# Setup phase reworked: LoRA code staging moved into the `cd` buffer, with the start-up order of all five engines rearranged around it

A Trainium2 kernel in raw Bass, reviewed for correctness before it was run.

## The reference

~~~python
import numpy as np
import jax
import jax.numpy as jnp
def _softmax(x, axis=-1):
    return jax.nn.softmax(x, axis=axis)
def _gelu(x):
    return jax.nn.gelu(x, approximate=True)
def _silu(x):
    return jax.nn.silu(x)
def _sigmoid(x):
    return jax.nn.sigmoid(x)
def _layernorm(x, axis=-1, eps=1e-05):
    m = jnp.mean(x, axis=axis, keepdims=True)
    v = jnp.var(x, axis=axis, keepdims=True)
    return (x - m) / jnp.sqrt(v + eps)
def _scatter_add(tgt, idx, src, axis=0):
    return tgt.at[idx].add(src)
def _segment_sum(src, seg, n):
    return jax.ops.segment_sum(src, seg, n)
kernel_name = 'mk_prb_d1_jaxref_r4_582514'
def setup_inputs(seed: int=0):
    np.random.seed(seed)
    _w = jnp.asarray
    def _L0_attn_setup():
        import jax, jax.numpy as jnp
        import numpy as np
        HEAD = 64
        def wkv6(r, k, v, w, u):
            B, T, C = r.shape
            N = C // HEAD
            shp = lambda a: a.reshape(B, T, N, HEAD).transpose(1, 0, 2, 3)
            rT, kT, vT = (shp(r), shp(k), shp(v))
            dT = jnp.exp(shp(w))
            uu = u[None]
            def step(S, inp):
                rt, kt, vt, dt = inp
                kv = vt[..., :, None] * kt[..., None, :]
                yt = jnp.einsum('bnj,bnij->bni', rt, S + uu[..., None, :] * kv)
                S = S * dt[..., None, :] + kv
                return (S, yt)
            S0 = jnp.zeros((B, N, HEAD, HEAD), r.dtype)
            _, ys = jax.lax.scan(step, S0, (rT, kT, vT, dT))
            return ys.transpose(1, 0, 2, 3).reshape(B, T, C)
        key = jax.random.key(seed)
        B, T, C = (2, 256, 256)
        N = C // HEAD
        depth, layer_id = (24, 12)
        r01 = layer_id / (depth - 1)
        r1a0 = 1.0 - layer_id / depth
        ddd = np.arange(C, dtype=np.float64) / C
        miu_x = (1.0 - ddd ** (0.6 * r1a0 ** 0.9)).reshape(1, 1, C).astype(np.float32)
        lam = np.stack([1.0 - ddd ** (0.9 * r1a0), 1.0 - ddd ** (0.9 * r1a0) - 0.4 * r01, 1.0 - ddd ** (0.4 * r1a0) - 0.6 * r01, 1.0 - ddd ** (0.2 * r1a0), 1.0 - ddd ** (0.2 * r1a0)]).reshape(5, 1, 1, C).astype(np.float32)
        n = np.arange(C, dtype=np.float64)
        td_miu = (-6.0 + 5.5 * (n / (C - 1)) ** (0.85 + 1.0 * r01 ** 0.5)).reshape(1, 1, C).astype(np.float32)
        zigzag = ((n + 1) % 3 - 1) * 0.1
        u = (r01 * (2.5 - n / (C - 1)) + zigzag).reshape(N, HEAD).astype(np.float32)
        ks = jax.random.split(key, 12)
        unif = lambda k, shape, s: jax.random.uniform(k, shape, jnp.float32, -s, s)
        x = jax.random.normal(ks[0], (B, T, C), jnp.float32)
        return {'x': x, 'miu_x': jnp.asarray(miu_x), 'lam': jnp.asarray(lam), 'A': unif(ks[1], (C, 160), 0.01), 'Bp': unif(ks[2], (5, 32, C), 0.01), 'td_miu': jnp.asarray(td_miu), 'tdA': unif(ks[3], (C, 64), 0.01), 'tdB': unif(ks[4], (64, C), 0.01), 'u': jnp.asarray(u), 'Wk': unif(ks[5], (C, C), 0.05 / C ** 0.5), 'Wv': unif(ks[6], (C, C), 0.5 / C ** 0.5), 'Wr': unif(ks[7], (C, C), 0.5 / C ** 0.5), 'Wo': unif(ks[8], (C, C), 0.5 / C ** 0.5), 'Wg1': unif(ks[9], (C, 160), 0.01), 'Wg2': unif(ks[10], (160, C), 0.01), 'gamma': jnp.ones((C,), jnp.float32), 'beta': jnp.zeros((C,), jnp.float32)}
    _L0_attn_in = _L0_attn_setup()
    def _L0_ffn_setup():
        import jax, jax.numpy as jnp
        import numpy as np
        B, S, D, H, E = (4, 512, 256, 512, 8)
        key = jax.random.key(seed)
        ks = jax.random.split(key, 8)
        scale = 0.02
        return {'x': jax.random.normal(ks[0], (B, S, D), dtype=jnp.float32), 'Wr': jax.random.normal(ks[1], (D, E), dtype=jnp.float32) * scale, 'br': jnp.zeros((E,), dtype=jnp.float32), 'W1': jax.random.normal(ks[2], (E, D, H), dtype=jnp.float32) * scale, 'b1': jnp.zeros((E, H), dtype=jnp.float32), 'W2': jax.random.normal(ks[3], (E, H, D), dtype=jnp.float32) * scale, 'b2': jnp.zeros((E, D), dtype=jnp.float32)}
    _L0_ffn_in = _L0_ffn_setup()
    _d = {'L0_attn_x': _L0_attn_in['x'], 'L0_attn_miu_x': _L0_attn_in['miu_x'], 'L0_attn_lam': _L0_attn_in['lam'], 'L0_attn_A': _L0_attn_in['A'], 'L0_attn_Bp': _L0_attn_in['Bp'], 'L0_attn_td_miu': _L0_attn_in['td_miu'], 'L0_attn_tdA': _L0_attn_in['tdA'], 'L0_attn_tdB': _L0_attn_in['tdB'], 'L0_attn_u': _L0_attn_in['u'], 'L0_attn_Wk': _L0_attn_in['Wk'], 'L0_attn_Wv': _L0_attn_in['Wv'], 'L0_attn_Wr': _L0_attn_in['Wr'], 'L0_attn_Wo': _L0_attn_in['Wo'], 'L0_attn_Wg1': _L0_attn_in['Wg1'], 'L0_attn_Wg2': _L0_attn_in['Wg2'], 'L0_attn_gamma': _L0_attn_in['gamma'], 'L0_attn_beta': _L0_attn_in['beta'], 'L0_ffn_Wr': _L0_ffn_in['Wr'], 'L0_ffn_br': _L0_ffn_in['br'], 'L0_ffn_W1': _L0_ffn_in['W1'], 'L0_ffn_b1': _L0_ffn_in['b1'], 'L0_ffn_W2': _L0_ffn_in['W2'], 'L0_ffn_b2': _L0_ffn_in['b2']}
    _x0 = _d['L0_attn_x']
    _d['L0_attn_x'] = jax.random.normal(jax.random.fold_in(jax.random.key(seed), 1), (4, 1024, 256), dtype=_x0.dtype)
    del _x0
    return _d
def reference(L0_attn_x, L0_attn_miu_x, L0_attn_lam, L0_attn_A, L0_attn_Bp, L0_attn_td_miu, L0_attn_tdA, L0_attn_tdB, L0_attn_u, L0_attn_Wk, L0_attn_Wv, L0_attn_Wr, L0_attn_Wo, L0_attn_Wg1, L0_attn_Wg2, L0_attn_gamma, L0_attn_beta, L0_ffn_Wr, L0_ffn_br, L0_ffn_W1, L0_ffn_b1, L0_ffn_W2, L0_ffn_b2):
    def _L0_attn_ref(x, miu_x, lam, A, Bp, td_miu, tdA, tdB, u, Wk, Wv, Wr, Wo, Wg1, Wg2, gamma, beta):
        import jax, jax.numpy as jnp
        import numpy as np
        HEAD = 64
        def wkv6(r, k, v, w, u):
            B, T, C = r.shape
            N = C // HEAD
            shp = lambda a: a.reshape(B, T, N, HEAD).transpose(1, 0, 2, 3)
            rT, kT, vT = (shp(r), shp(k), shp(v))
            dT = jnp.exp(shp(w))
            uu = u[None]
            def step(S, inp):
                rt, kt, vt, dt = inp
                kv = vt[..., :, None] * kt[..., None, :]
                yt = jnp.einsum('bnj,bnij->bni', rt, S + uu[..., None, :] * kv)
                S = S * dt[..., None, :] + kv
                return (S, yt)
            S0 = jnp.zeros((B, N, HEAD, HEAD), r.dtype)
            _, ys = jax.lax.scan(step, S0, (rT, kT, vT, dT))
            return ys.transpose(1, 0, 2, 3).reshape(B, T, C)
        B, T, C = x.shape
        N = C // HEAD
        x_last = jnp.concatenate([jnp.zeros_like(x[:, :1]), x[:, :-1]], axis=1)
        b_a = x_last - x
        xx = x + b_a * miu_x
        h = jnp.tanh(xx @ A).reshape(5, B * T, 32)
        miu = jnp.einsum('smk,skc->smc', h, Bp).reshape(5, B, T, C) + lam
        x5 = x[None] + b_a[None] * miu
        w_in, k_in, v_in, r_in, g_in = (x5[0], x5[1], x5[2], x5[3], x5[4])
        w = td_miu + jnp.tanh(w_in @ tdA) @ tdB
        k = k_in @ Wk.T * jnp.exp(jnp.minimum(w, 0.0))
        v = v_in @ Wv.T
        r = r_in @ Wr.T
        g = jnp.tanh(g_in @ Wg1) @ Wg2
        y = wkv6(r, k, v, w, u)
        yh = y.reshape(B, T, N, HEAD)
        mean = yh.mean(-1, keepdims=True)
        var = yh.var(-1, keepdims=True)
        yn = (yh - mean) / jnp.sqrt(var + 1e-05 * N)
        yn = yn.reshape(B, T, C) * gamma + beta
        return yn * g @ Wo.T
    def _L0_ffn_ref(x, Wr, br, W1, b1, W2, b2):
        import jax, jax.numpy as jnp
        import numpy as np
        B, S, D, H, E = (4, 512, 256, 512, 8)
        d = x.shape[-1]
        tokens = x.reshape(-1, d)
        logits = tokens @ Wr + br
        probs = jax.nn.softmax(logits, axis=-1)
        expert = jnp.argmax(probs, axis=-1)
        max_prob = jnp.take_along_axis(probs, expert[:, None], axis=-1)
        h = jax.nn.relu(jnp.einsum('td,edh->teh', tokens, W1) + b1[None])
        y = jnp.einsum('teh,ehd->ted', h, W2) + b2[None]
        out = jnp.take_along_axis(y, expert[:, None, None], axis=1)[:, 0, :]
        return (out * max_prob).reshape(x.shape)
    x = L0_attn_x
    xn = _layernorm(x, axis=-1)
    x = x + _L0_attn_ref(xn, L0_attn_miu_x, L0_attn_lam, L0_attn_A, L0_attn_Bp, L0_attn_td_miu, L0_attn_tdA, L0_attn_tdB, L0_attn_u, L0_attn_Wk, L0_attn_Wv, L0_attn_Wr, L0_attn_Wo, L0_attn_Wg1, L0_attn_Wg2, L0_attn_gamma, L0_attn_beta) + _L0_ffn_ref(xn, L0_ffn_Wr, L0_ffn_br, L0_ffn_W1, L0_ffn_b1, L0_ffn_W2, L0_ffn_b2)
    return x
_drawn_inputs = setup_inputs
def setup_inputs(seed=0):
    import zlib
    import numpy as np
    out = dict(_drawn_inputs(seed))
    spreads = {'L0_attn_gamma': (1.0, 0.6),
     'L0_attn_beta': (0.0, 0.8),
     'L0_ffn_br': (0.0, 0.34),
     'L0_ffn_b1': (0.0, 0.8),
     'L0_ffn_b2': (0.0, 0.393)}
    factors = {'L0_attn_miu_x': 8.0,
     'L0_attn_lam': 8.0,
     'L0_attn_A': 8.0,
     'L0_attn_Bp': 8.0,
     'L0_attn_td_miu': 8.0,
     'L0_attn_tdA': 8.0,
     'L0_attn_tdB': 8.0,
     'L0_attn_u': 8.0,
     'L0_attn_Wk': 8.0,
     'L0_attn_Wv': 8.0,
     'L0_attn_Wr': 8.0,
     'L0_attn_Wo': 8.0,
     'L0_attn_Wg1': 8.0,
     'L0_attn_Wg2': 8.0,
     'L0_ffn_W1': 3.218}
    for name, (base, spread) in spreads.items():
        noise = np.random.default_rng([zlib.crc32(name.encode()), seed]).standard_normal(out[name].shape)
        drawn = base * np.exp(spread * noise) if base else spread * noise
        out[name] = jnp.asarray(drawn.astype(out[name].dtype))
    for name, factor in factors.items():
        out[name] = (out[name] * factor).astype(out[name].dtype)
    return out
~~~

## The kernel before

This version failed with a data race:

~~~text
RaceCondition: Single-core race (core 0)
READ(cdh_d) without proper synchronization with prior op WRITE(cdh_d) that updates s_ch1 to 80, but this READ only waited on s_ch1 >= 64. Both are SDMA packets (numbered per (queue, engine) ring, over the whole run, in the order their producers registered them): prior is packets on HWDGE queue of SP (qSPDynamicHW) engines 0,1,2,3,4,5,6,7,8,9,10,11,12,13,14,15 (#59 on engine 0); current is packets on HWDGE queue of SP (qSPDynamicHW) engines 0,1,2,3,4,5,6,7,8,9,10,11,12,13,14,15 (#67 on engine 0): same ring (engine 0), but no packet from #59 up to (not including) #67 carries DMB, and a bit on th [cut]
Prior Instruction I-12531 :  SP DMACopy wait:S[s_hi]>=4 out=[dt.float32@cdh_d_set+7680:[[20480, 32], [1, 640]]] in=[dt.float32@S_set:[[1024, 32], [1, 640]]] queue=qSPDynamicHW mode=Copy oob_is_err=True cce_op=AluOpType.bypass single_packet=False ant_dge_precooked=True  update:S[s_ch1]+=16
Current Instruction I-12542 :  SP DMACopy wait:S[s_cl0]>=128 out=[dt.float32@cd_set:[[2560, 32], [128, 10], [1, 128]]] in=[dt.float32@cdh_d_set:[[4096, 160], [1024, 2], [1, 128]]] queue=qSPDynamicHW mode=Copy oob_is_err=True cce_op=AluOpType.bypass single_packet=False ant_dge_precooked=False  update:S[s_cr0]+=16
~~~

Parts that the change does not touch are left out, as marked.

~~~python
from contextlib import ExitStack
import numpy as np
import concourse.bass as bass
from concourse import mybir
F32 = mybir.dt.float32
F32R = mybir.dt.float32r
I32 = mybir.dt.int32
U32 = mybir.dt.uint32
ALU = mybir.AluOpType
ACT = mybir.ActivationFunctionType
AX = mybir.AxisListType
P = 128
NB, T, C = 4, 1024, 256
TOK = NB * T
CC = C // P
HEAD = 64
H2 = P // HEAD
NT = TOK // P
NCH = T // P
HID, E = 512, 8
HC = HID // P
LORA, NS = 32, 5
GR = NS * LORA
TDR = 64
GROUPS = CC * H2
EPS_LN = 1e-5
EPS_GN = 1e-5 * GROUPS
LEAF = 64
LEVELS = [0, 1, 2, 4, 8, 16, 32]
UB = NB // 2
UN = UB * P
QT = P // 4
NU = 2 * NCH
FT = (TOK + E * (P - 1)) // P
EACH = [0 if h == 0 else 2 if h > 3 and h % 3 == 1 else 3 for h in range(NU - 2)]
FIRST = [sum(EACH[:h]) for h in range(NU - 1)]
LAST = list(range(FIRST[-1], FT))
MX, TDM, UU, LAM = [CC * n for n in range(4)]
NVEC = LAM + CC * NS
IDN, TRI, ONE = 0, P, 2 * P
SPARE = 3 * P
NCONST = SPARE + 1
RANK8 = 0
TILE_AT = RANK8 + E * NT
TILE_NO = TILE_AT + E * NT
IOTA = TILE_NO + FT * (E - 1)
ROW = IOTA + P
NROUTE = ROW + NT
CODES = NS * TOK
COLS = CC * UN
CHUNK_TOT = sum(COLS // B for B in (1, 2, 4, 8, 16, 32, 64))
NLEV = len(LEVELS)
NPAIR = NLEV + 1
LSTEP = 512 // (CC * UB)
NGROW = 7
NJ = 2 * NB
TC5 = NS * P
CSN, CRN = 64, 64
def seq(u, c):
# ... lines 60 to 64 left out
def program(nc, io):
    with ExitStack() as ctx:
        def sb(name, shape, dt=F32):
            return ctx.enter_context(nc.sbuf_tensor(name, shape, dt))
        xnT = sb("xnT", [P, CC, NB, T + 1])
        w1 = sb("w1", [P, E * CC * HID])
        w2 = sb("w2", [P, E * HC * C])
# ... lines 72 to 83 left out
        S = sb("S", [P, 2, UB * CC, P])
# ... lines 85 to 89 left out
        src_row = sb("src_row", [P, FT], I32)
        dst_row = sb("dst_row", [P, FT], I32)
        spare = sb("spare", [P, FT])
        of_row = sb("of_row", [P, FT, 2])
        prob = sb("prob", [P, NT])
        expert = sb("expert", [1, FT], I32)
        small = sb("small", [P, 96])
        cd = sb("cd", [P, 2, NS, UN])
        mix = sb("mix", [P, 3, CC, UB, P])
        ba = sb("ba", [P, CC, UB, P])
        R = sb("R", [P, 2, CC, UB, P])
        K = sb("K", [P, 2, CC, UB, P])
        D = sb("D", [P, 2, 2 * CC * UN])
        V = sb("V", [P, 2, UB, C])
        tg = sb("tg", [P, 2, UN + UB * QT])
        tw = sb("tw", [UB * TDR, P])
        AT = sb("AT", [P, 2, H2, CC, UB, P])
        AP_ = sb("AP_", [P, H2, CC, UB, LEAF])
        Ku = sb("Ku", [P, CC, UB, P])
        sq = sb("sq", [P, UB, C])
        yn = sb("yn", [P, UB, C])
        z = sb("z", [P, UB, C])
        Kt, zT = yn, sq
        res = sb("res", [P, 2, UB, C])
        xs = sb("xs", [P, 2, C])
        xsT = sb("xsT", [P, CC, P])
        w1s = sb("w1s", [P, CC, HC, P])
        hsT = sb("hsT", [P, HC, P])
        ys = sb("ys", [P, 2, C])
        b2t = sb("b2t", [P, 2, C])
        cdx = sb("cdx", [P, TC5])
        gn2 = sb("gn2", [P, 2, UB * GROUPS])
        gv, gy = (gn2[:, n, :] for n in range(2))
        G2 = ctx.enter_context(nc.psum_tensor("G2", [P, 1024], F32))
        F2 = ctx.enter_context(nc.psum_tensor("F2", [P, 1024], F32))
        YB = ctx.enter_context(nc.psum_tensor("YB", [P, 1024], F32))
        G = [G2[:, 0:512], G2[:, 512:1024]]
        FA, FB = F2[:, 0:512], F2[:, 512:1024]
        LL = ctx.enter_context(nc.psum_tensor("LL", [P, 1024], F32))
        L = [LL[:, 0:512], LL[:, 512:1024]]
        pairs = LL[:, :].rearrange("p (g n) -> p g n", n=LSTEP)
        Y, BB = YB[:, 0:512], YB[:, 512:1024]
        xn_d = nc.dram_tensor("xn_d", [1 + TOK, C], F32, kind="Internal").ap()
        tile_d = nc.dram_tensor("tile_d", [P * FT, 2], F32, kind="Internal").ap()
        cdh_d = nc.dram_tensor("cdh_d", [LORA, CODES], F32, kind="Internal").ap()
        cdl_d = nc.dram_tensor("cdl_d", [LORA, CODES], F32, kind="Internal").ap()
        s = {n: ctx.enter_context(nc.semaphore("s_" + n)) for n in (
            "cv cn c1 c2 w x0 x1 x2 x3 x4 x5 x6 x7 xk ch0 ch1 cl0 cl1 z_pool omx bn ag ve rs nm xna xnd tr tc sc lg xx hm h hi lo "
            "ls bst wvc ew1 ew2 "
            "step exp cnt slot ent tz kept back srow drow ex "
            "cr0 cr1 "
            "ba mm m x tA tw tB d km k vm v rm r gm tg "
            "ku lev a gr big spread "
            "kT kt y sq S_dec sm S_new gg va gv gy yg ym yb z zt zc om o st0 st1 "
            "xs0 xs1 b20 b21 bp fxt fx fw fhm fh fym fy ys0 ys1 "
            "out").split()}
        def cvec(col, cc):
            return vec[:, col + cc:col + cc + 1]
        def flat(a):
            return a.rearrange("p b n -> p (b n)")
        def flat4(a):
            return a.rearrange("p c b n -> p (c b n)")
        def heads(a):
            return a.rearrange("p (g i) -> p g i", i=HEAD)
        def bcast(a, n):
            return a.rearrange("p (g o) -> p g o", o=1).broadcast_to([a.shape[0], a.shape[1], n])
        ident = con[:, IDN:IDN + P]
        aT = AT[:, 0].rearrange("p h c b n -> p (h c b n)")
        aT1 = AT[:, 1].rearrange("p h c b n -> p (h c b n)")
        rout = aT1[:, 0:NROUTE]
        xall = w1[:, 0:NT * C].rearrange("p (n c) -> p n c", n=NT)
        xxb = [D[:, u, :].rearrange("p (c n) -> p c n", c=CC) for u in range(2)]
        xtok = w2[:, 0:NT * C].rearrange("p (n c) -> p n c", n=NT)
        codes_f = [t[:, :, :, :, :].rearrange("p u c b n -> p (u c b n)")[:, 0:TC5] for t in (R, K)]
        codes_h = [V[:, :, :, :].rearrange("p u b c -> p (u b c)")[:, 0:TC5], S[:, :, :, :].rearrange("p u g i -> p (u g i)")[:, 0:TC5]]
        codes_l = [aT[:, 0:TC5], cdx[:, :]]
        lgs = w1s[:, 0, :, :].rearrange("p k n -> p (k n)")[:, 0:NT * E]
        wA = tg[:, 0, 0:CC * GR].rearrange("p (c n) -> p c n", c=CC)
        wrt = w1s[:, 1, 0, 0:CC * E].rearrange("p (c n) -> p c n", c=CC)
        braw = mix[:, :, :, :, :].rearrange("p s c b n -> p (s c b n)")[:, 0:NS * C].rearrange("p (s n) -> p s n", s=NS)
        mhalf = small[:, 59:60]
        omx = small[:, 56:58]
        xdr = io["x"].rearrange("(j t p) c -> j p t c", j=NJ, t=4)
        ores = io["out"][0:TOK, :].rearrange("(u b k p) c -> k u p b c", u=2, b=UB, k=NCH)
        xkr = xn_d[1:1 + TOK, :].rearrange("(j t p) c -> j p t c", j=NJ, t=4)
        def xrow(j, shift):
            return xnT[:, :, j // 2, 512 * (j % 2) + shift:512 * (j % 2) + shift + 512]
        def moments_of(j):
            h = j % 2
            return (small[:, 64 * h:64 * h + 24].rearrange("p (t k) -> p t k", t=4),
                    small[:, 24 + 12 * h:32 + 12 * h].rearrange("p (t k) -> p t k", t=4),
                    small[:, 32 + 12 * h:36 + 12 * h], small[:, 88 + 4 * h:92 + 4 * h])
        def pair_of(j):
            return G if j % 2 == 0 else [FA, FB]
        def kept(d, j, t):
            return d[:, TC5 * (4 * j + t):TC5 * (4 * j + t + 1)]
        def xunit(u, c, shift):
            return xnT[:, :, UB * u:UB * (u + 1), c * P + shift:c * P + shift + P]
        def mixture(u, c, n):
            return mix[:, n % 3, :, :, :]
        def mixed_in(u, c, n, cc):
            return mixture(u, c, n)[:, cc, :, :].rearrange("p b n -> p (b n)")
        def tiles_of(h):
            return ([None] * 3 + list(range(FIRST[h], FIRST[h] + EACH[h])))[-3:]
        def totals(u, B):
            at = 0 if B == 1 else sum(COLS // b for b in (1, 2, 4, 8, 16, 32, 64) if b < B)
            return D[:, u, at:at + COLS // B]
        USE = {n: i for i, n in enumerate(("m0", "m1", "tw", "m2", "d", "k", "m3", "v", "m4", "r", "tg"))}
        def bank(u, c, name):
            return G[(USE[name] + u) % 2]
        def both(u, c):
            return G2[:, :].rearrange("p (b n) -> p b n", b=UB)
        def setup_done(eng):
            eng.wait_ge(s["sc"], NJ)
            eng.wait_ge(s["hm"], NJ)
            eng.wait_ge(s["h"], NJ)
            eng.wait_ge(s["hi"], NJ)
            eng.wait_ge(s["lo"], NJ)
            eng.wait_ge(s["ls"], 1)
        def tensor_program(pe):
            def ln_transpose(j):
                pe.wait_ge(s["xna"], j + 1)
                pe.wait_ge(s["xnd"], j + 1)
# ... lines 213 to 219 left out
                i1.then_inc(s["tr"])
            def ln_logits(j):
                pe.wait_ge(s["tc"], j + 1)
                if j == 0:
# ... lines 224 to 228 left out
                i1.then_inc(s["lg"])
            def ln_codes(j):
                pe.wait_ge(s["xx"], j + 1)
                if j:
# ... lines 233 to 238 left out
                i1.then_inc(s["hm"])
            def counts():
                oh = flat(res[:, 0, :, :])[:, 256:512]
                pe.wait_ge(s["step"], 8)
                pe.matmul(L[1][:, 0:NT * E], con[:, TRI:TRI + P], oh, start=True, stop=True)
                pe.matmul(L[1][:, NT * E:2 * NT * E], con[:, ONE:ONE + P], oh, start=True, stop=True).then_inc(s["cnt"])
            def mixed(u, c, n):
# ... lines 246 to 263 left out
                for cc in range(CC):
                    i1 = pe.matmul(bk[:, cc * UN:(cc + 1) * UN], bst[:, n, cc * P:(cc + 1) * P], cd[:, u, n, :].bitcast(F32R), start=True, stop=True)
                i1.then_inc(s["mm"])
            def decay_down(u, c):
                q = seq(u, c)
                pe.wait_ge(s["x"], nth(u, c, 0))
# ... lines 270 to 322 left out
            def level(u, c, li):
# ... lines 324 to 334 left out
                for cc in range(CC):
                    for b in range(UB):
                        for k in range(P // LEAF):
                            at = slice(LEAF * k, LEAF * (k + 1))
                            for h in range(H2):
                                rows = slice(HEAD * h, HEAD * (h + 1))
                                now = R[rows, u, cc, b, at]
                                if li:
                                    B = LEVELS[li]
# ... lines 344 to 367 left out
            def read_out(u, c, b):
                q = seq(u, c)
                if b == 0:
                    if c == NCH - 1:
                        pe.wait_ge(s["gr"], NGROW * (q + 1))
                    pe.wait_ge(s["spread"], q + 1)
# ... lines 374 to 378 left out
                    else:
                        pe.wait_ge(s["z_pool"], 4)
                for cc in range(CC):
                    at = b * C + cc * P
# ... lines 383 to 398 left out
            def gate_up(u, c):
                q = seq(u, c)
                pe.wait_ge(s["tg"], q + 1)
                if c < NCH - 1:
                    pe.wait_ge(s["S_new"], q + 1)
                else:
# ... lines 405 to 452 left out
            def half(h):
# ... lines 454 to 461 left out
                if fa is not None:
                    hidden(fa)
                decay_down(u, c + 1)
                read_out(u, c, 0)
                level(*v, 0)
# ... lines 467 to 470 left out
                level(*v, 1)
                read_out(u, c, 1)
                key(u, c + 1)
                level(*v, 2)
                if fb is not None:
                    tokens(fb)
                state(u, c)
                mixed(u, c + 1, 3)
                value(u, c + 1)
                if fb is not None:
                    hidden(fb)
                level(*v, 3)
                mixed(u, c + 1, 4)
                receptance(u, c + 1)
                level(*v, 4)
                if fb is not None:
                    down(fb)
                if fc is not None:
                    tokens(fc)
                level(*v, 5)
                gate_up(u, c)
                if fc is not None:
                    hidden(fc)
                level(*v, 6)
                gated_back(u, c)
                gate_down(u, c + 1)
                block(*v)
                output(u, c)
                if fc is not None:
                    down(fc)
            for j in range(NJ):
                ln_transpose(j)
                if j:
                    ln_logits(j - 1)
                if j == NJ - 1:
                    mixed(0, 0, 0)
                    mixed(0, 0, 1)
                if j:
                    ln_codes(j - 1)
            ln_logits(NJ - 1)
            pe.wait_ge(s["w"], 256)
            decay_down(0, 0)
            ln_codes(NJ - 1)
            mixed(0, 0, 2)
            decay_up(0, 0)
            counts()
            key(0, 0)
            mixed(0, 0, 3)
            pe.wait_ge(s["wvc"], 1)
            value(0, 0)
            mixed(0, 0, 4)
            receptance(0, 0)
            setup_done(pe)
            pe.wait_ge(s["step"], 9)
            level(0, 0, 0)
            mixed(1, 0, 0)
            gate_down(0, 0)
            level(0, 0, 1)
            mixed(1, 0, 1)
            level(0, 0, 2)
            decay_down(1, 0)
            mixed(1, 0, 2)
            level(0, 0, 3)
            decay_up(1, 0)
            level(0, 0, 4)
            key(1, 0)
            mixed(1, 0, 3)
            level(0, 0, 5)
            value(1, 0)
            mixed(1, 0, 4)
            level(0, 0, 6)
            receptance(1, 0)
            block(0, 0)
            gate_down(1, 0)
            for h in range(NU - 2):
                half(h)
            c = NCH - 1
            level(1, c, 0)
            tokens(LAST[0])
# ... lines 550 to 577 left out
        def vector_program(dve):
# ... lines 579 to 599 left out
            def shifted(j):
# ... lines 601 to 604 left out
                i1.then_inc(s["xx"])
            def low_codes(j):
                dve.wait_ge(s["hi"], j + 1)
                if j > 1:
                    dve.wait_ge(s[f"cl{j % 2}"], CSN * (j // 2))
                dve.tensor_tensor(codes_l[j % 2].bitcast(F32R), codes_f[j % 2], codes_h[j % 2], ALU.subtract).then_inc(s["lo"])
            def logits():
                dve.wait_ge(s["lg"], NJ)
                dve.wait_ge(s["c1"], 48)
# ... lines 614 to 637 left out
            def step(n, i1):
                i1.then_inc(s["step"])
                dve.wait_ge(s["step"], n)
            def less_maximum():
                dve.wait_ge(s["ls"], 1)
                step(4, dve.tensor_reduce(m1, Lg, AX.X, ALU.max))
                dve.tensor_tensor(ex, Lg, bcast(m1, E), ALU.subtract).then_inc(s["step"])
            def probabilities():
                dve.wait_ge(s["exp"], 1)
                step(6, dve.tensor_reduce(m1, ex, AX.X, ALU.add))
# ... lines 648 to 660 left out
                dve.tensor_tensor(oh, rank8, bcast(m1, E), ALU.is_equal).then_inc(s["step"])
            def totals_of_tiles():
                dve.wait_ge(s["step"], 9)
                for e in range(E):
                    i1 = dve.tensor_tensor_scan(ex[:, :, e], tot[:, :, e], tot[:, :, e], 0.0, ALU.add, ALU.bypass)
                step(10, i1)
            def tiles_of_experts():
                cnt = ex[:, NT - 1, :]
                cmp = lgs.rearrange("p (e j) -> p e j", e=E)
# ... lines 670 to 707 left out
            def mixed(u, c, n):
# ... lines 709 to 729 left out
                i1.then_inc(s["m"])
            def added(u, c, n):
                dve.wait_ge(s["m"], nth(u, c, n))
                buf = mixture(u, c, n)
# ... lines 734 to 741 left out
            def level(u, c, li):
# ... lines 743 to 752 left out
                else:
                    B = LEVELS[li]
# ... lines 755 to 758 left out
            def grow(u, c, B, i):
# ... lines 760 to 774 left out
                dve.tensor_tensor(totals(u, 2 * B), tt[:, :, 0], tt[:, :, 1], ALU.mult).then_inc(s["gr"])
            def levels(u, c, *of):
                for li in of:
                    level(u, c, li)
# ... lines 779 to 806 left out
            def normed(u, c):
                q = seq(u, c)
                dve.wait_ge(s["gy"], q + 1)
                if c < NCH - 1:
                    dve.wait_ge(s["sm"], q + 1)
                dve.tensor_tensor(heads(flat(yn)), heads(Y[:, :]), bcast(gy, HEAD), ALU.mult).then_inc(s["yg"])
# ... lines 813 to 829 left out
            def half(h):
# ... lines 831 to 833 left out
                mixed(u, c + 1, 0)
                added(u, c + 1, 0)
                mixed(u, c + 1, 1)
                added(u, c + 1, 1)
                levels(*v, 0)
                mixed(u, c + 1, 2)
                if fa is not None:
                    expert_out(fa)
                added(u, c + 1, 2)
                levels(*v, 1)
                key(u, c + 1)
                decay_state(u, c)
                levels(*v, 2)
                add_state(u, c)
                mixed(u, c + 1, 3)
                added(u, c + 1, 3)
                variance(u, c)
                levels(*v, 3)
                normed(u, c)
                mixed(u, c + 1, 4)
                levels(*v, 4)
                if fb is not None:
                    expert_out(fb)
                if h == 0:
                    rows_of_tiles()
                affine(u, c)
                levels(*v, 5)
                added(u, c + 1, 4)
                gated(u, c)
                levels(*v, 6)
                grow(*v, 64, 6)
                if fc is not None:
                    expert_out(fc)
            dve.wait_ge(s["z_pool"], 1)
            dve.wait_ge(s["cv"], 16)
            dve.tensor_scalar(omx, vec[:, MX:MX + CC], -1.0, 1.0, ALU.mult, ALU.add).then_inc(s["omx"])
            moments(0)
            for j in range(NJ):
                normalise(j)
                if j:
                    shifted(j - 1)
                if j + 1 < NJ:
                    moments(j + 1)
                if j > 1:
                    low_codes(j - 2)
                if j == 2:
                    weights()
                elif j == 4:
                    centred()
            shifted(NJ - 1)
            mixed(0, 0, 0)
            added(0, 0, 0)
            low_codes(NJ - 2)
            mixed(0, 0, 1)
            added(0, 0, 1)
            logits()
            less_maximum()
            mixed(0, 0, 2)
            added(0, 0, 2)
            low_codes(NJ - 1)
            probabilities()
            key(0, 0)
            mixed(0, 0, 3)
            added(0, 0, 3)
            totals_of_tiles()
            mixed(0, 0, 4)
            added(0, 0, 4)
            tiles_of_experts()
            setup_done(dve)
            dve.wait_ge(s["z_pool"], 3)
            levels(0, 0, 0)
            places()
            slots()
            places_of_tiles()
            levels(0, 0, 1)
            mixed(1, 0, 0)
            added(1, 0, 0)
            levels(0, 0, 2)
            mixed(1, 0, 1)
            added(1, 0, 1)
            levels(0, 0, 3)
            mixed(1, 0, 2)
            added(1, 0, 2)
            levels(0, 0, 4)
            experts_of_tiles()
            key(1, 0)
            mixed(1, 0, 3)
            added(1, 0, 3)
            levels(0, 0, 5)
            mixed(1, 0, 4)
            added(1, 0, 4)
            levels(0, 0, 6)
            grow(0, 0, 64, 6)
            for h in range(NU - 2):
                half(h)
            c = NCH - 1
            levels(1, c, 0)
            levels(1, c, 1)
            levels(1, c, 2)
            variance(0, c)
            expert_out(LAST[0])
            levels(1, c, 3)
            normed(0, c)
            affine(0, c)
            levels(1, c, 4)
            gated(0, c)
            levels(1, c, 5)
            expert_out(LAST[1])
            levels(1, c, 6)
            grow(1, c, 64, 6)
            expert_out(LAST[2])
# ... lines 945 to 949 left out
        def scalar_program(act):
# ... lines 951 to 956 left out
            def columns(j):
# ... lines 958 to 965 left out
                i1.then_inc(s["sc"])
            def codes(j):
                act.wait_ge(s["hm"], j + 1)
                if j > 1:
                    act.wait_ge(s["lo"], j - 1)
                act.activation(codes_f[j % 2].rearrange("p (t g) -> p t g", g=NS), YB[:, 0:TC5].rearrange("p (g t) -> p t g", g=NS), ACT.Tanh).then_inc(s["h"])
                act.wait_ge(s["h"], j + 1)
                if j > 1:
                    act.wait_ge(s[f"ch{j % 2}"], CSN * (j // 2))
                act.activation(codes_h[j % 2].bitcast(F32R), codes_f[j % 2], ACT.Copy).then_inc(s["hi"])
            def counted():
                act.wait_ge(s["cnt"], 1)
                for n in range(2):
                    i1 = act.activation(flat(res[:, 1, :, :])[:, 256 * n:256 * (n + 1)], L[1][:, 256 * n:256 * (n + 1)], ACT.Copy)
                i1.then_inc(s["step"])
            def exponentials():
                ex = flat(res[:, 0, :, :])[:, 0:256]
                act.wait_ge(s["step"], 5)
                act.activation(ex, ex, ACT.Exp).then_inc(s["exp"])
            def decay_down(u, c):
                q = seq(u, c)
                act.wait_ge(s["tA"], q + 1)
# ... lines 988 to 1087 left out
            def half(h):
# ... lines 1089 to 1091 left out
                if fa is not None:
                    tokens(fa)
                    last_bias(fa)
                decay_down(u, c + 1)
                key_back(u, c)
                if fa is not None:
# ... lines 1098 to 1104 left out
                value(u, c + 1)
                if fb is not None:
                    rectified(fb)
                    weights(fb + 1)
                if h == 0:
                    weights(0)
                receptance(u, c + 1)
                if fc is not None:
                    tokens(fc)
                    last_bias(fc)
                bonus(u, c + 1)
                if fc is not None:
                    rectified(fc)
                gated_back(u, c)
                gate_down(u, c + 1)
                if fc is not None:
                    weights(fc + 1)
                if v == (1, 0):
                    act.wait_ge(s["z_pool"], 5)
                block(*v)
                spread(*v)
                out(u, c)
            act.dma_start(vec[:, :], io["vec"]).then_inc(s["cv"], 16)
            act.dma_start(con[:, :], io["con"]).then_inc(s["cn"], 16)
            for dst, src in ((wrt, io["Wr"].rearrange("(c p) n -> p c n", p=P)),
                             (wA, io["A"].rearrange("(c p) n -> p c n", p=P)), (brr[:, :], io["br"].partition_broadcast(P))):
                act.dma_start(dst, src).then_inc(s["c1"], 16)
            act.wait_ge(s["z_pool"], 1)
            act.activation(small[:, 60:61], mhalf, ACT.Identity)
            act.wait_ge(s["omx"], 1)
            for j in range(NJ + 1):
                if j < NJ:
                    normalise(j)
                if j > 1:
                    codes(j - 2)
                if j < NJ:
                    columns(j)
            act.wait_ge(s["w"], 256)
            decay_down(0, 0)
            codes(NJ - 1)
            j = NJ - 1
            act.wait_ge(s["hi"], NJ)
            for t in range(4):
                act.dma_start(kept(cdh_d, j, t), codes_h[j % 2][LORA * t:LORA * (t + 1), :]).then_inc(s[f"ch{j % 2}"], 16)
            exponentials()
            decay(0, 0)
            counted()
            bonus(0, 0)
            act.wait_ge(s["bst"], 1)
            act.wait_ge(s["lo"], NJ)
            act.wait_ge(s["ch0"], CSN * NB)
            value(0, 0)
            receptance(0, 0)
            gate_down(0, 0)
            decay_down(1, 0)
            decay(1, 0)
            value(1, 0)
            receptance(1, 0)
            bonus(1, 0)
            act.wait_ge(s["z_pool"], 4)
            block(0, 0)
            spread(0, 0)
            gate_down(1, 0)
            for h in range(NU - 2):
                half(h)
            c = NCH - 1
            tokens(LAST[0])
            last_bias(LAST[0])
            rectified(LAST[0])
            weights(LAST[1])
            squares(0, c)
            tokens(LAST[1])
            last_bias(LAST[1])
            rectified(LAST[1])
            weights(LAST[2])
            gated_back(0, c)
            tokens(LAST[2])
            last_bias(LAST[2])
            out(0, c)
            rectified(LAST[2])
            weights(LAST[3])
# ... lines 1186 to 1193 left out
        def gpsimd_program(pool):
# ... lines 1195 to 1198 left out
            def difference(u, c):
# ... lines 1200 to 1202 left out
                if q < 2:
                    pool.wait_ge(s["tc"], 4 * u + 3)
                elif c == NCH // 2:
                    pool.wait_ge(s["tc"], NJ)
                pool.tensor_tensor(ba[:, :, :, :], xunit(u, c, 0), xunit(u, c, 1), ALU.subtract).then_inc(s["ba"])
# ... lines 1208 to 1210 left out
            def tokens(f):
# ... lines 1212 to 1216 left out
                pool.indirect_dma_start(xs[:, f % 2, :], None, xn_d, bass.IndirectOffsetOnAxis(src_row[:, f:f + 1], 0)).then_inc(s[f"xs{f % 2}"], 16)
            landed = [("out", 16 * (NCH + 1))]
            def after_last_sum(name, count):
                pool.wait_ge(s[landed[-1][0]], landed[-1][1])
# ... lines 1221 to 1229 left out
                pool.wait_ge(s["o"], seq(u, c) + 1)
                after_last_sum(f"st{u}", 16 * (c + 1))
                pool.dma_start(ores[c, u, :, :, :], res[:, u, :, :], accum_op=ALU.add).then_inc(s[f"st{u}"], 16)
            def half(h):
                u, c = h % 2, h // 2
                fa, fb, fc = tiles_of(h)
                if fa is not None:
                    tokens(fa + 2)
                if h:
                    attention_rows((h - 1) % 2, (h - 1) // 2)
                if fa is not None:
                    expert_rows(fa)
                if fb is not None:
                    tokens(fb + 2)
                deviation(u, c)
                if h == 0:
                    tokens(0)
                    tokens(1)
                if fb is not None:
                    expert_rows(fb)
                if fc is not None:
                    tokens(fc + 2)
                if c + 1 + u < NCH:
                    difference(1 - u, c + 1 + u)
                if fc is not None:
                    expert_rows(fc)
            pool.memset(mhalf, -0.5)
            pool.memset(xnT[:, :, :, 0:1], 0.0).then_inc(s["z_pool"])
            pool.memset(hsT[:, :, :], 0.0).then_inc(s["z_pool"])
            pool.wait_ge(s["z_pool"], 2)
            pool.memset(AP_[:, :, :, :, :], 0.0).then_inc(s["z_pool"])
            for j in range(NJ):
                inverse_deviation(j)
                if j == 6:
                    difference(0, 0)
            pool.wait_ge(s["lo"], NJ)
            pool.wait_ge(s["ch1"], CSN * NB)
            pool.memset(S[:, :, :, :], 0.0)
            pool.wait_ge(s["cl0"], CSN * NB)
            pool.memset(aT, 0.0).then_inc(s["z_pool"])
            difference(1, 0)
            pool.wait_ge(s["ent"], 2)
            pool.wait_ge(s["tz"], 16)
            for t in range(NT):
                pool.indirect_dma_start(tile_d, bass.IndirectOffsetOnAxis(entry[:, t:t + 1], 0), kept_of[:, t, :], None).then_inc(s["kept"], 16)
                if t == 18:
                    difference(0, 1)
            pool.wait_ge(s["kept"], 16 * NT)
            pool.dma_start(of_row[:, :, :], tile_d.rearrange("(p f) o -> p f o", f=FT)).then_inc(s["back"], 16)
            pool.wait_ge(s["ex"], 1)
            pool.memset(aT1, 0.0).then_inc(s["z_pool"])
            for h in range(NU - 2):
                half(h)
            c = NCH - 1
            tokens(LAST[2])
            attention_rows(1, c - 1)
            expert_rows(LAST[0])
            tokens(LAST[3])
            deviation(0, c)
            expert_rows(LAST[1])
            attention_rows(0, c)
            expert_rows(LAST[2])
            deviation(1, c)
            expert_rows(LAST[3])
            attention_rows(1, c)
        def sync_program(sp):
            def load(j):
                sp.dma_start(xall[:, 4 * j:4 * j + 4, :], xdr[j, :, :, :]).then_inc(s[f"x{j}"], 16)
            def keep_codes(j):
                if j < NJ - 1:
                    sp.wait_ge(s["hi"], j + 1)
                    for t in range(4):
                        sp.dma_start(kept(cdh_d, j, t), codes_h[j % 2][LORA * t:LORA * (t + 1), :]).then_inc(s[f"ch{j % 2}"], 16)
                sp.wait_ge(s["lo"], j + 1)
                for t in range(4):
                    sp.dma_start(kept(cdl_d, j, t), codes_l[j % 2][LORA * t:LORA * (t + 1), :]).then_inc(s[f"cl{j % 2}"], 16)
            def codes(u, c):
                q = seq(u, c)
                if c:
                    sp.wait_ge(s["mm"], nth(u, c - 1, 4))
                if c == NCH // 2:
                    sp.wait_ge(s["ch1"], CSN * NB)
                    sp.wait_ge(s["cl1"], CSN * NB)
                for k in range(4):
                    src = (cdl_d if k % 2 else cdh_d).rearrange("r (s b t) -> r s b t", s=NS, b=NB)
                    sp.dma_start(cd[LORA * k:LORA * (k + 1), u, :, :].rearrange("r s (b n) -> r s b n", b=UB),
                                 src[:, :, UB * u:UB * (u + 1), c * P:(c + 1) * P]).then_inc(s[f"cr{u}"], 16)
            def bias(f):
                if f > 1:
                    sp.wait_ge(s["fy"], f - 1)
                e = sp.value_load(expert[0:1, f:f + 1], min_val=0, max_val=E - 1)
                sp.dma_start(b2t[:, f % 2, :], io["b2"][bass.ds(e * C, C)].partition_broadcast(P)).then_inc(s[f"b2{f % 2}"], 16)
            def half(h):
                u, c = h % 2, h // 2
                if c + 1 + u < NCH:
                    codes(1 - u, c + 1 + u)
                for f in tiles_of(h):
                    if f is not None:
                        bias(f + 1)
            for j in range(NJ):
                load(j)
            for q in range(4):
                sp.dma_start(braw[LORA * q:LORA * (q + 1), :, :], io["Bp"].rearrange("s r c -> r s c")).then_inc(s["c2"], 16)
            sp.dma_start(rout, io["rout"]).then_inc(s["c2"], 16)
            for dst, src in (
                    (tdA[:, :, :], io["tdA"].rearrange("(c p) n -> p c n", p=P)), *((tdB[TDR * b:TDR * (b + 1), :], io["tdB"]) for b in range(UB)),
                    (wk[:, :, :], io["WkT"].rearrange("(c p) n -> p c n", p=P)),
                    (wv[:, :, :], io["WvT"].rearrange("(c p) n -> p c n", p=P)),
                    (wr[:, :, :], io["WrT"].rearrange("(c p) n -> p c n", p=P)),
                    (wg1[:, :, :], io["Wg1"].rearrange("(c p) n -> p c n", p=P)),
                    (wo[:, :, :], io["WoT"].rearrange("(c p) n -> p c n", p=P)),
                    (wg2[:, 0, :], io["Wg2"][0:P, :]), *((wg2[LORA * g:LORA * (g + 1), 1, :], io["Wg2"][P:GR, :]) for g in range(4)),
                    (gab[:, 0, :], io["gamma"].partition_broadcast(P)), (gab[:, 1, :], io["beta"].partition_broadcast(P)),
                    (msk[:, :, :], io["msk"])):
                sp.dma_start(dst, src).then_inc(s["w"], 16)
            sp.wait_ge(s["z_pool"], 2)
            sp.dma_start(xn_d[0:1, :], hsT[0:1, 0:CC, :]).then_inc(s["xk"], 16)
            sp.dma_start(tile_d.rearrange("(p f) o -> p (f o)", f=FT), hsT[:, 0:1, 0:2 * FT]).then_inc(s["tz"], 16)
            for j in range(NJ):
                sp.wait_ge(s["xna"], j + 1)
                sp.wait_ge(s["xnd"], j + 1)
                sp.dma_start(xkr[j, :, :, :], xtok[:, 4 * j:4 * j + 4, :]).then_inc(s["xk"], 16)
                keep_codes(j)
                if j in (3, 7):
                    u = j // 4
                    sp.wait_ge(s["ch0"], CSN * (j // 2 + 1))
                    sp.wait_ge(s["cl0"], CSN * (j // 2 + 1))
                    codes(u, 0)
            sp.dma_start(b1c[:, :], io["b1c"]).then_inc(s["ew1"], 16)
            for e in range(E):
                sp.dma_start(w1[:, e * CC * HID:(e + 1) * CC * HID].rearrange("p (c n) -> p c n", c=CC),
                             io["W1"][e].rearrange("(c p) n -> p c n", p=P)).then_inc(s["ew1"], 16)
            sp.wait_ge(s["xk"], 16 * (NJ + 1))
            sp.wait_ge(s["tr"], NJ)
            for e in range(E):
                sp.dma_start(w2[:, e * HC * C:(e + 1) * HC * C].rearrange("p (c n) -> p c n", c=HC),
                             io["W2"][e].rearrange("(c p) n -> p c n", p=P)).then_inc(s["ew2"], 16)
            codes(0, 1)
            sp.wait_ge(s["ex"], 1)
            bias(0)
            for k in range(NCH):
                at = slice(NB * P * k, NB * P * (k + 1))
                sp.dma_start(io["out"][at, :], io["x"][at, :]).then_inc(s["out"], 16)
            sp.dma_start(io["out"][TOK:TOK + P, :], io["x"][0:P, :]).then_inc(s["out"], 16)
            for h in range(NU - 2):
                half(h)
            for f in LAST[1:]:
                bias(f)
            sp.wait_ge(s["out"], 16 * (NCH + 1))
            sp.wait_ge(s["st0"], 16 * NCH)
            sp.wait_ge(s["st1"], 16 * NCH)
            for u in range(2):
                sp.wait_ge(s[f"ys{u}"], 16 * ((FT + 1 - u) // 2))
        tensor_program(nc.tensor)
        vector_program(nc.vector)
        scalar_program(nc.scalar)
        gpsimd_program(nc.gpsimd)
        sync_program(nc.sync)
def constants():
# ... lines 1389 to 1394 left out
    rout[:, RANK8:RANK8 + NT * E] = np.tile(E - np.arange(E), NT)
    rout[:, TILE_AT:TILE_AT + E * NT] = np.tile(P * np.arange(NT), E)
# ... lines 1397 to 1406 left out
def kernel(**inp):
# ... lines 1408 to 1423 left out
    io = {k: nc.dram_tensor(f"in_{k}", v.shape, mybir.dt.from_np(v.dtype), kind="ExternalInput").ap()
          for k, v in arrays.items()}
    io["out"] = nc.dram_tensor("out", (TOK + P, C), F32, kind="ExternalOutput").ap()
    program(nc, io)
    r = _run(nc, [{f"in_{k}": v for k, v in arrays.items()}], core_ids=[0])
    return r.results[0]["out"][0:TOK].reshape(NB, T, C)
~~~

## The change

The raw reshape of the tanh codes means that one chunk's codes come from almost every token tile, so the first code reads now wait until the tiles they need have been stored. Because `cd` is idle until then, its two halves serve as the staging buffers for the high and low code parts. This frees `V`, `S`, `aT` and the extra `cdx` tensor. With those buffers free, the zero memsets move to the start of the GpSimd program. The code and logit work of the last tile finishes before the first mixtures, and the routing steps are interleaved with those mixtures.

~~~diff
--- before.py
+++ after.py
@@ -116,9 +116,8 @@
         w1s = sb("w1s", [P, CC, HC, P])
         hsT = sb("hsT", [P, HC, P])
         ys = sb("ys", [P, 2, C])
         b2t = sb("b2t", [P, 2, C])
-        cdx = sb("cdx", [P, TC5])
         gn2 = sb("gn2", [P, 2, UB * GROUPS])
         gv, gy = (gn2[:, n, :] for n in range(2))
         G2 = ctx.enter_context(nc.psum_tensor("G2", [P, 1024], F32))
         F2 = ctx.enter_context(nc.psum_tensor("F2", [P, 1024], F32))
@@ -160,10 +159,11 @@
         xall = w1[:, 0:NT * C].rearrange("p (n c) -> p n c", n=NT)
         xxb = [D[:, u, :].rearrange("p (c n) -> p c n", c=CC) for u in range(2)]
         xtok = w2[:, 0:NT * C].rearrange("p (n c) -> p n c", n=NT)
         codes_f = [t[:, :, :, :, :].rearrange("p u c b n -> p (u c b n)")[:, 0:TC5] for t in (R, K)]
-        codes_h = [V[:, :, :, :].rearrange("p u b c -> p (u b c)")[:, 0:TC5], S[:, :, :, :].rearrange("p u g i -> p (u g i)")[:, 0:TC5]]
-        codes_l = [aT[:, 0:TC5], cdx[:, :]]
+        cdf = cd[:, :, :, :].rearrange("p u s n -> p (u s n)")
+        codes_h = [cdf[:, 2 * u * TC5:(2 * u + 1) * TC5] for u in range(2)]
+        codes_l = [cdf[:, (2 * u + 1) * TC5:(2 * u + 2) * TC5] for u in range(2)]
         lgs = w1s[:, 0, :, :].rearrange("p k n -> p (k n)")[:, 0:NT * E]
         wA = tg[:, 0, 0:CC * GR].rearrange("p (c n) -> p c n", c=CC)
         wrt = w1s[:, 1, 0, 0:CC * E].rearrange("p (c n) -> p c n", c=CC)
         braw = mix[:, :, :, :, :].rearrange("p s c b n -> p (s c b n)")[:, 0:NS * C].rearrange("p (s n) -> p s n", s=NS)
@@ -497,24 +497,21 @@
                 block(*v)
                 output(u, c)
                 if fc is not None:
                     down(fc)
-            for j in range(NJ):
-                ln_transpose(j)
-                if j:
-                    ln_logits(j - 1)
-                if j == NJ - 1:
-                    mixed(0, 0, 0)
-                    mixed(0, 0, 1)
+            for j in range(NJ + 1):
+                if j < NJ:
+                    ln_transpose(j)
                 if j:
                     ln_codes(j - 1)
-            ln_logits(NJ - 1)
+                    ln_logits(j - 1)
             pe.wait_ge(s["w"], 256)
+            mixed(0, 0, 0)
+            mixed(0, 0, 1)
+            counts()
             decay_down(0, 0)
-            ln_codes(NJ - 1)
             mixed(0, 0, 2)
             decay_up(0, 0)
-            counts()
             key(0, 0)
             mixed(0, 0, 3)
             pe.wait_ge(s["wvc"], 1)
             value(0, 0)
@@ -880,32 +877,32 @@
                     weights()
                 elif j == 4:
                     centred()
             shifted(NJ - 1)
+            low_codes(NJ - 2)
+            low_codes(NJ - 1)
+            logits()
+            less_maximum()
+            probabilities()
+            setup_done(dve)
             mixed(0, 0, 0)
             added(0, 0, 0)
-            low_codes(NJ - 2)
             mixed(0, 0, 1)
             added(0, 0, 1)
-            logits()
-            less_maximum()
+            totals_of_tiles()
             mixed(0, 0, 2)
             added(0, 0, 2)
-            low_codes(NJ - 1)
-            probabilities()
+            tiles_of_experts()
             key(0, 0)
             mixed(0, 0, 3)
             added(0, 0, 3)
-            totals_of_tiles()
-            mixed(0, 0, 4)
-            added(0, 0, 4)
-            tiles_of_experts()
-            setup_done(dve)
-            dve.wait_ge(s["z_pool"], 3)
-            levels(0, 0, 0)
             places()
             slots()
             places_of_tiles()
+            mixed(0, 0, 4)
+            added(0, 0, 4)
+            dve.wait_ge(s["z_pool"], 3)
+            levels(0, 0, 0)
             levels(0, 0, 1)
             mixed(1, 0, 0)
             added(1, 0, 0)
             levels(0, 0, 2)
@@ -1131,29 +1128,27 @@
                 act.dma_start(dst, src).then_inc(s["c1"], 16)
             act.wait_ge(s["z_pool"], 1)
             act.activation(small[:, 60:61], mhalf, ACT.Identity)
             act.wait_ge(s["omx"], 1)
-            for j in range(NJ + 1):
+            for j in range(NJ + 2):
                 if j < NJ:
                     normalise(j)
                 if j > 1:
                     codes(j - 2)
                 if j < NJ:
                     columns(j)
-            act.wait_ge(s["w"], 256)
-            decay_down(0, 0)
-            codes(NJ - 1)
             j = NJ - 1
             act.wait_ge(s["hi"], NJ)
             for t in range(4):
                 act.dma_start(kept(cdh_d, j, t), codes_h[j % 2][LORA * t:LORA * (t + 1), :]).then_inc(s[f"ch{j % 2}"], 16)
+            setup_done(act)
             exponentials()
+            act.wait_ge(s["w"], 256)
+            counted()
+            decay_down(0, 0)
             decay(0, 0)
-            counted()
             bonus(0, 0)
             act.wait_ge(s["bst"], 1)
-            act.wait_ge(s["lo"], NJ)
-            act.wait_ge(s["ch0"], CSN * NB)
             value(0, 0)
             receptance(0, 0)
             gate_down(0, 0)
             decay_down(1, 0)
@@ -1256,18 +1251,15 @@
             pool.memset(mhalf, -0.5)
             pool.memset(xnT[:, :, :, 0:1], 0.0).then_inc(s["z_pool"])
             pool.memset(hsT[:, :, :], 0.0).then_inc(s["z_pool"])
             pool.wait_ge(s["z_pool"], 2)
+            pool.memset(S[:, :, :, :], 0.0)
             pool.memset(AP_[:, :, :, :, :], 0.0).then_inc(s["z_pool"])
+            pool.memset(aT, 0.0).then_inc(s["z_pool"])
             for j in range(NJ):
                 inverse_deviation(j)
                 if j == 6:
                     difference(0, 0)
-            pool.wait_ge(s["lo"], NJ)
-            pool.wait_ge(s["ch1"], CSN * NB)
-            pool.memset(S[:, :, :, :], 0.0)
-            pool.wait_ge(s["cl0"], CSN * NB)
-            pool.memset(aT, 0.0).then_inc(s["z_pool"])
             difference(1, 0)
             pool.wait_ge(s["ent"], 2)
             pool.wait_ge(s["tz"], 16)
             for t in range(NT):
@@ -1306,11 +1298,8 @@
             def codes(u, c):
                 q = seq(u, c)
                 if c:
                     sp.wait_ge(s["mm"], nth(u, c - 1, 4))
-                if c == NCH // 2:
-                    sp.wait_ge(s["ch1"], CSN * NB)
-                    sp.wait_ge(s["cl1"], CSN * NB)
                 for k in range(4):
                     src = (cdl_d if k % 2 else cdh_d).rearrange("r (s b t) -> r s b t", s=NS, b=NB)
                     sp.dma_start(cd[LORA * k:LORA * (k + 1), u, :, :].rearrange("r s (b n) -> r s b n", b=UB),
                                  src[:, :, UB * u:UB * (u + 1), c * P:(c + 1) * P]).then_inc(s[f"cr{u}"], 16)
@@ -1349,12 +1338,14 @@
                 sp.wait_ge(s["xna"], j + 1)
                 sp.wait_ge(s["xnd"], j + 1)
                 sp.dma_start(xkr[j, :, :, :], xtok[:, 4 * j:4 * j + 4, :]).then_inc(s["xk"], 16)
                 keep_codes(j)
-                if j in (3, 7):
-                    u = j // 4
-                    sp.wait_ge(s["ch0"], CSN * (j // 2 + 1))
-                    sp.wait_ge(s["cl0"], CSN * (j // 2 + 1))
+                if j > 5:
+                    u = j - 6
+                    sp.wait_ge(s["ch0"], CSN * NB)
+                    sp.wait_ge(s["cl0"], CSN * NB)
+                    sp.wait_ge(s["ch1"], CSN * (3 + u))
+                    sp.wait_ge(s["cl1"], CSN * (3 + u))
                     codes(u, 0)
             sp.dma_start(b1c[:, :], io["b1c"]).then_inc(s["ew1"], 16)
             for e in range(E):
                 sp.dma_start(w1[:, e * CC * HID:(e + 1) * CC * HID].rearrange("p (c n) -> p c n", c=CC),
~~~

## The check

The check is the build for the chip, then a run in the instruction-level simulator with its race detector on. The run must end, and the outputs must be finite and agree with the reference within bounds. The ways it can end:

A. it passes
B. a data race: two accesses to the same memory (SBUF, PSUM or DRAM) that nothing orders, a PSUM bank conflict among them
C. a semaphore race: a wait that different increments can meet, or an increment or clear that is not ordered with a wait and can change what the wait sees
D. deadlock or hang: instructions wait on each other for ever, whether the build finds the cycle, the simulator stops, or the run times out
E. NaN or inf turns up in an output or on the way
F. wrong values: finite, but they differ from the reference by more than the check allows
G. a read of memory that was never written or still holds another tile's data, or an access out of bounds
H. the build refuses the kernel: no space, an operand or instruction that the hardware rules do not allow, or a check of the builder such as low-precision accumulation
I. the chip stops the program with an error

## The review, before the run

**Reported race, `cdh_d`/`cdl_d`.** `kept(d, j, t)` stores token n, group g at column 5n+g, and `codes` reads `(s b t)` with s stride 4096.
- For u=0, c=0 the highest column is 4·4096+1024+127 = 17535. Tile j covers columns 2560j to 2560j+2559, so tiles 0 to 6 are needed.
- At j=6 SP waits for `ch0`, `cl0` ≥ 256 (tiles 0, 2, 4, 6) and `ch1`, `cl1` ≥ 192 (tiles 1, 3, 5). That is exact.
- Tile 7 starts at column 17920, so the ACT-queue store still in flight is disjoint from this read.
- For u=1 the highest column is 19583, in tile 7. The waits at j=7 are 256 on all four semaphores.
- Later `codes` calls follow on SP, so dropping the `NCH // 2` waits is safe.

**Semaphore values.** `ch1` is raised from two queues. ACT's tile-7 stores follow its own `ch1 >= 192` wait in `codes(7)`, so they cannot meet SP's 192 early. `w` gets 16 loads, which is 256. `cr0` and `cr1` get 64 per call.

**Staging in `cd`.** `cdf` has 2560 columns. The slices are h0 0:640, l0 640:1280, h1 1280:1920 and l1 1920:2560.
- `codes(0, 0)` overwrites the first half after `hi >= 7`, `lo >= 7` and both even store counts are full.
- `codes(1, 0)` overwrites the second half after `lo >= 8`, `ch1 >= 256` and `cl1 >= 256`.
- ACT's rewrite of `codes_h` waits for `lo` and `ch`. DVE's rewrite of `codes_l` waits for `cl`. Safe.

**Early memsets.** `S`, `AP_` and `aT` have no earlier user in the code shown. `z_pool` still reads 3 after `AP_`, 4 after `aT` and 5 after `aT1`. `S` precedes both increments on the same engine.

**Aliases.** `R` and `K` (`codes_f`), `D` (`xxb`) and `tg` (`wA`) are reused only after `setup_done` on ACT and DVE, which covers `hm`, `h`, `hi` and `lo` at 8. PE waits for `setup_done` and `step >= 9` before writing L in `level`.

**Deadlock.** DVE reaches step 8 before any mixture. PE runs `mixed(0,0,0)`, `mixed(0,0,1)`, then `counts`. ACT runs `exponentials`, then `counted`. DVE then passes step 9 in `totals_of_tiles`. `difference(1, 0)` now gets its buffer later, but nothing in `places`, `slots` or `places_of_tiles` appears to need GpSimd's later work. ACT's `range(NJ + 2)` gives `codes(0)` to `codes(7)` once each. No cycle found.

**Least trusted place: the swap on PE.** Formerly trip j=1 ran `ln_transpose(1)`, `ln_logits(0)`, `ln_codes(0)`. Now `ln_codes(0)` precedes `ln_logits(0)`.

`ln_codes` multiplies by `wA`, which lives in `tg[:, 0, ...]`. An ACT-queue DMA fills it and counts on `c1`, alongside `wrt` and `brr` (three loads, 48). `ln_logits` opens with `pe.wait_ge(s["tc"], j + 1)` and then `if j == 0:`, whose natural body is `pe.wait_ge(s["c1"], 48)`, since `wrt` is first used there. In the old order that one wait also covered `wA`.

The visible head of `ln_codes` waits only for `xx` and then has `if j:`, presumably the `h` wait for YB. Its six hidden lines fit that wait, three loops and a wrapped matmul, leaving little room for another wait.

Nothing else supplies the order. `xx` comes from DVE, whose visible `c1` wait is in `logits()`, much later. ACT issues the loads but shows no wait on them. The Trainium skill's DMA page says data is known to have landed only when the full completion count arrives, so time elapsed does not count as ordering. If the wait is where it appears to be, PE's first read of `tg` is unordered with the load, and the detector would report it before any later code runs.

**Numerics.** The hi/lo split and layouts are unchanged. Removing `cdx` lowers SBUF use.

Chances: A 30, B 58, C 2, D 4, E 1, F 2, G 2, H 1, I 0.

Forecast: B

## The result

The version failed with a data race.

~~~text
RaceCondition: Single-core race (core 0)
READ(tg) without proper synchronization with prior op WRITE(tg) that updates s_c1 to 32, but this READ only waited on s_c1 >= 0. The prior op is SDMA packets on HWDGE queue of Activation (qActDynamicHW) engines 0,1,2,3,4,5,6,7,8,9,10,11,12,13,14,15 (#3 on engine 0).
Prior Instruction I-8777 : ACT DMACopy out=[dt.float32@tg_set:[[640, 128], [160, 2], [1, 160]]] in=[dt.float32@in_A_set:[[160, 128], [20480, 2], [1, 160]]] queue=qActDynamicHW mode=Copy oob_is_err=True cce_op=AluOpType.bypass single_packet=False ant_dge_precooked=True  update:S[s_c1]+=16
Current Instruction I-71 :  PE Matmult wait:S[s_xx]>=1 out=[dt.float32@YB_set:[[1024, 32], [1, 128]]] in=[dt.float32@D_set:[[2048, 128], [1, 128]], dt.float32@tg_set:[[640, 128], [1, 32]]] start_tensor_calc=True stop_tensor_calc=False tile_size=(128, 32) tile_position=(0, 0) 
~~~

## The repair

A later version passed the same check. Against the failing version:

~~~diff
--- before.py
+++ after.py
@@ -214,28 +214,28 @@
                     pe.wait_ge(s["cn"], 16)
                 elif j > 1:
                     pe.wait_ge(s["sc"], j - 1)
                 for cc in range(CC):
                     for t in range(4):
                         i1 = pe.transpose(pair_of(j)[cc][:, P * t:P * (t + 1)], xtok[:, 4 * j + t, cc * P:(cc + 1) * P], ident)
                 i1.then_inc(s["tr"])
             def ln_logits(j):
                 pe.wait_ge(s["tc"], j + 1)
-                if j == 0:
-                    pe.wait_ge(s["c1"], 48)
                 for t in range(4):
                     n = 4 * j + t
                     for cc in range(CC):
                         i1 = pe.matmul(L[0][:, n * E:(n + 1) * E], xrow(j, 1)[:, cc, t * P:(t + 1) * P], wrt[:, cc, :], start=(cc == 0), stop=(cc == 1))
                 i1.then_inc(s["lg"])
             def ln_codes(j):
                 pe.wait_ge(s["xx"], j + 1)
-                if j:
+                if j == 0:
+                    pe.wait_ge(s["c1"], 48)
+                else:
                     pe.wait_ge(s["h"], j)
                 for g in range(NS):
                     for cc in range(CC):
                         for t in range(4):
                             i1 = pe.matmul(YB[LORA * t:LORA * (t + 1), g * P:(g + 1) * P], wA[:, cc, LORA * g:LORA * (g + 1)],
                                            xxb[j % 2][:, cc, t * P:(t + 1) * P], start=(cc == 0), stop=(cc == 1), tile_position=(0, LORA * t))
                 i1.then_inc(s["hm"])
             def counts():
                 oh = flat(res[:, 0, :, :])[:, 256:512]
~~~

## Which parts matter

Each of these was run through the same check:

- only the part of the repair at lines 223 to 224 (from `if j == 0:`) of the failing version: failed with a data race, as before
- only the part of the repair at lines 232 to 232 (from `if j:`) of the failing version: passed the check

## Why

**The fault.** The weight `wA` is a view of `tg`: `wA = tg[:, 0, 0:CC * GR]`. A DMA on the ACT queue fills it. It is the second of three loads that count on `c1`: `wrt`, `wA`, then `brr`. Counted in order they bring `c1` to 16, 32 and 48. The tool's `WRITE(tg) that updates s_c1 to 32` is therefore the load of `wA`.

On PE, the only wait for that count in the LayerNorm trips stood in `ln_logits`:

- `if j == 0:`
- `pe.wait_ge(s["c1"], 48)`

`ln_codes` also reads `wA`, but it waited only for `s["xx"]` and, when `j` is not zero, for `s["h"]`. For j = 0 its safety came from call order.

**What the change did.** Before, trip j = 1 of the PE loop ran `ln_transpose(1)`, `ln_logits(0)`, `ln_codes(0)`. The `c1` wait came ahead of the first use of `wA`, and every later PE instruction inherited it. The change wrote `ln_codes(j - 1)` above `ln_logits(j - 1)`, so `ln_codes(0)` runs before PE has waited on `c1` at all.

**The message.** The reader is a PE Matmult with `wait:S[s_xx]>=1`, which is `j + 1` for j = 0. It reads 32 columns of `tg` from its start, so g = 0 and cc = 0. It writes 32 partitions from the start of `YB`, so t = 0. That is the first matmul of `ln_codes(0)`. `only waited on s_c1 >= 0` says that no path to it carried a `c1` wait. The `xx` chain gives none: the DVE wait for `c1`, in `logits()`, comes after all the calls of `shifted`.

**The repair.** The new lines in `ln_codes` remove the race:

- `if j == 0:`
- `pe.wait_ge(s["c1"], 48)`
- `else:`

The run of that part alone passed. It orders PE's first use of `wA` after the load, so it cures the race and does not merely silence the checker. The value 48 is the total of the three loads that share `c1`, so it proves that `wrt` has landed too.

Removing the wait from `ln_logits` is tidying: run alone, it failed with a data race as before. With the new wait in place, `ln_logits(0)` follows `ln_codes(0)` on the same engine, so its own wait is redundant.

Swapping the two calls back in the PE loop would also put the wait first; this was not run.

The rest of the rework (staging in `cd`, early memsets, new `ch`/`cl` waits) is kept by the repair, and the whole passed. The earlier `cdh_d` race is therefore gone as well.

The evidence does not show whether the load had in fact landed when PE read `tg` in the simulated run. It shows only that nothing ordered the two.

## On a chip

It could do harm on a chip: if the load of `wA` were late, PE would multiply by whatever `tg` held, and the codes of the first 512 tokens could be wrong without any error. The Trainium skill's DMA page says only the full semaphore count shows that the data has landed, and by the code PE had waited for no count of `c1`. Whether the load is ever that late is not shown; it is issued early, ahead of ACT's own LayerNorm work, so the harm may be rare.

## The review in hindsight

The review chose B and named the right buffer, reader and missing wait. The deciding step was to ask what the swap did to a guard that is taken only once: "In the old order that one wait also covered `wA`." It then checked whether another engine carried the order, and closed that with "`xx` comes from DVE, whose visible `c1` wait is in `logits()`, much later."

The bodies of `ln_logits` and `ln_codes` were left out, so it inferred the place of the wait from `if j == 0:` and from the number of hidden lines. The repair diff confirms both: five hidden lines in `ln_logits` begin with the `c1` wait, and six in `ln_codes` hold the `h` wait, three loops and a two-line matmul. It marked this as inference and left 30 for a pass, which was fair.

The places it called safe, such as the staging in `cd`, the `ch`/`cl` counts and the early memsets, survived unchanged in the version that passed. No real flaw stands out.

## What to carry to other kernels

When two calls on one engine change places, list every wait inside each, above all those under `if j == 0:`, and ask which later reads relied on them. A one-time wait for a load belongs ahead of the first instruction that uses any of the loaded buffers, and the first user can change when calls move. Several loads that share one semaphore and are in flight together need the wait for their total. That the load was issued long before does not order it; look for a wait on its full count that reaches the reader.
